# A change to a kernel

A Trainium2 kernel in raw Bass. Each change is traced through the code before it is run; then its result is given, and at the end why.

## The inputs

From the reference program:

~~~python
kernel_name = 'mk_adj_preln_d1_adj_512_03c6d8'
_drawn_inputs = setup_inputs
def setup_inputs(seed: int = 0):
    np.random.seed(seed)
    _w = jnp.asarray
    def _rec_inputs():
        import jax
        import jax.numpy as jnp
        _gk = jax.random.key(seed)
        x = 7.34e-05 + 1 * jax.random.normal(jax.random.fold_in(_gk, 1), (16, 1024, 512), jnp.float32)
        _w = (1.0 + jnp.arange(1024, dtype=jnp.float32)) ** -0.5
        _w = _w / _w.mean()
        _pij = jnp.clip(0.015625 * _w[:, None] * _w[None, :], 0.0, 1.0)
        _a = jax.random.uniform(jax.random.fold_in(_gk, 2), (1024, 1024)) < _pij
        _a = jnp.logical_or(_a, jnp.swapaxes(_a, -1, -2))
        _a = jnp.logical_or(_a, jnp.eye(1024, dtype=bool))
        _af = _a.astype(jnp.float32)
        adj = _af
        return x, adj
    x, adj = _rec_inputs()
    def _L0_gnn_setup():
        import jax, jax.numpy as jnp
        import numpy as np
        B, N, D, H = (16, 1025, 512, 8)
        LN_EPS = 1e-05
        def _make_mask(key, n):
            n_proto = n - 1
            adj = jax.random.bernoulli(key, 0.03, (n_proto, n_proto)).astype(jnp.float32)
            adj = jnp.clip(adj + adj.T + jnp.eye(n_proto, dtype=jnp.float32), 0.0, 1.0)
            mask = jnp.zeros((n, n), dtype=jnp.float32)
            mask = mask.at[0, :].set(1.0).at[:, 0].set(1.0)
            mask = mask.at[1:, 1:].set(adj)
            return mask
        key = jax.random.key(seed)
        ks = jax.random.split(key, 7)
        s = 1.0 / np.sqrt(D)
        return {'x': jax.random.normal(ks[0], (B, N, D), dtype=jnp.float32), 'w_qkv': jax.random.uniform(ks[1], (D, 3 * D), dtype=jnp.float32, minval=-s, maxval=s), 'w_proj': jax.random.uniform(ks[2], (D, D), dtype=jnp.float32, minval=-s, maxval=s), 'b_proj': jnp.zeros((D,), dtype=jnp.float32), 'ln_gamma': jnp.ones((D,), dtype=jnp.float32), 'ln_beta': jnp.zeros((D,), dtype=jnp.float32), 'attn_mask': _make_mask(ks[3], N)}
    _L0_gnn_all = _L0_gnn_setup()
    _L0_gnn_in = {k: v for k, v in _L0_gnn_all.items() if k in ('w_qkv', 'w_proj', 'b_proj', 'ln_gamma', 'ln_beta', )}
    del _L0_gnn_all
    return {
        "x": x,
        "adj": adj,
        "L0_gnn_w_qkv": _L0_gnn_in["w_qkv"],
        "L0_gnn_w_proj": _L0_gnn_in["w_proj"],
        "L0_gnn_b_proj": _L0_gnn_in["b_proj"],
        "L0_gnn_ln_gamma": _L0_gnn_in["ln_gamma"],
        "L0_gnn_ln_beta": _L0_gnn_in["ln_beta"],
    }
def setup_inputs(seed=0):
    import zlib
    import numpy as np
    out = dict(_drawn_inputs(seed))
    spreads = {'L0_gnn_b_proj': (0.0, 0.1), 'L0_gnn_ln_gamma': (1.0, 0.2), 'L0_gnn_ln_beta': (0.0, 0.1)}
    factors = {}
    for name, (base, spread) in spreads.items():
        noise = np.random.default_rng([zlib.crc32(name.encode()), seed]).standard_normal(out[name].shape)
        drawn = base * np.exp(spread * noise) if base else spread * noise
        out[name] = jnp.asarray(drawn.astype(out[name].dtype))
    for name, factor in factors.items():
        out[name] = (out[name] * factor).astype(out[name].dtype)
    return out
~~~

## The kernel

This version passes the check below. Parts that the changes do not touch are left out, as marked.

~~~python
# ... lines 1 to 3 stand in the diff
from concourse import mybir
P = 128
B, N, D = 16, 1024, 512
HEADS = 8
HD = D // HEADS
TILES = N // P
KT = D // P
PAIRS = HEADS // 2
CHUNKS = TILES // 2
SLOTS = PAIRS * TILES
# ... lines 14 to 17 left out
F16 = mybir.dt.float16
# ... lines 19 to 28 left out
H_SCALE_LOG2 = 8
W_TOP_LOG2 = 13
ATT_LOG2 = -8
OUT_OF_PSUM = 2.0 ** (ATT_LOG2 - H_SCALE_LOG2)
P_SCALE = 2.0 ** 14
# ... lines 34 to 40 stand in the diff
    (("qk", 3, 1), 0), (("qk", 3, 2), 0), (("qk", 3, 3), 0), (("v", 0, 0), 1),
    (("v", 0, 1), 1), (("qk", 0, 0), 1), (("qk", 0, 1), 1), (("v", 0, 2), 1),
    (("qk", 0, 2), 1), (("v", 0, 3), 1), (("proj", 0), 0), (("proj", 1), 0),
# ... lines 44 to 57 stand in the diff
    unit, of = SLOT[s]
# ... lines 59 to 71 stand in the diff
    with ExitStack() as ctx:
        def sb(name, shape, dt):
            return ctx.enter_context(nc.sbuf_tensor(name, shape, dt))
        def psum(name, shape, dt):
            return ctx.enter_context(nc.psum_tensor(name, shape, dt))
        def sem(name):
            return ctx.enter_context(nc.semaphore(name))
# ... lines 79 to 86 left out
        ident = sb("ident", [P, P], F32)
        ht = sb("ht", [P, 2, KT, N], F16)
        ht_hi, ht_lo = ht[:, 0], ht[:, 1]
        q_hi = sb("q_hi", [P, 2, N], F16)
        q_lo = sb("q_lo", [P, 2, N], F16)
        k_hi = sb("k_hi", [P, 2, N], F16)
        k_lo = sb("k_lo", [P, 2, N], F16)
# ... lines 94 to 108 stand in the diff
        inv_b = sb("inv_b", [P, 2, 2 * P], F32)
        o_f = sb("o_f", [P, 2, 2 * P], F32)
# ... lines 111 to 120 left out
        x_next = w_stage[:].rearrange("p k n -> p (k n)")[:, 0:TILES * D].rearrange("p (t n) -> p t n", t=TILES)
        h_rows = [h_first[:], *(x_next[:, t, :].bitcast(F16) for t in range(TILES - 1))]
        probs = (probs_even[:], w_stage[:].rearrange("p k n -> p (k n)")[:, TILES * D:].rearrange("p (h n) -> p h n", h=2))
# ... lines 124 to 130 left out
        clamped_bits = sb("clamped_bits", [P, 2], I32)
        w_scale = sb("w_scale", [P, 2], I32)
# ... lines 133 to 139 stand in the diff
        ps_o = psum("ps_o", [P, 2 * P], F32)
        ps_f = psum("ps_f", [P, HALF], F32)
        spare = [ps_f[:], *(ps_t[:, half].rearrange("p a n -> p (a n)") for half in range(2))]
        late = {2: ps_f[:], 3: ps_s[:, 0, 0:HALF], 4: ps_s[:, 0, HALF:N], 5: ps_s[:, 1, 0:HALF], 6: ps_s[:, 1, HALF:N],
# ... lines 144 to 150 left out
        x_next_loaded = [sem(f"x_next_loaded{half}") for half in range(2)]
# ... lines 152 to 157 left out
        consts_ready = sem("consts_ready")
        w_spread_out = sem("w_spread_out")
        w_prep = sem("w_prep")
        w_top_ready = sem("w_top_ready")
        w_max_ready = sem("w_max_ready")
        scale_ready = sem("scale_ready")
        w_high = sem("w_high")
        w_ready = sem("w_ready")
# ... lines 166 to 172 stand in the diff
        inv_out = sem("inv_out")
        inv_back = [sem(f"inv_back{c}") for c in range(2)]
        transposed = sem("transposed")
        pt_high = sem("pt_high")
        pt_ready = sem("pt_ready")
        heads_ready = sem("heads_ready")
# ... lines 179 to 193 left out
        h_turned = [sem(f"h_turned{t}") for t in range(TILES)]
# ... lines 195 to 206 left out
        def count(unit, b):
            if unit[0] in ("proj", "ht"):
                return b * TILES + unit[1] + 1
            if unit[0] == "qk":
                return (b * PAIRS + unit[1]) * 4 + unit[2] + 1
            return (b * 2 + unit[1]) * 4 + unit[2] + 1
        def since(eng, signal, n):
            if isinstance(n, int) and n <= 0:
                return
            eng.wait_ge(signal, n)
# ... lines 217 to 226 left out
        def run(batch):
            for b in range(B):
# ... lines 229 to 238 stand in the diff
                    sp.wait_ge(out_stored[r], 16 * stores(b, t - RING))
                elif b == 0:
                    sp.wait_ge(done["ht"], t + 1)
                else:
                    sp.wait_ge(out_stored[r], 16 * stores(b - 1, t + RING))
                sp.dma_start(xt[:, r, :], x_tiles[b * TILES + t]).then_inc(x_loaded[r], 16)
            def store(b, t):
                r = t % RING
                sp.wait_ge(out_ready, b * TILES + t + 1)
                sp.dma_start(out_tiles[b * TILES + t], xt[:, r, :]).then_inc(out_stored[r], 16)
            def turn_rows(b, t):
                sp.wait_ge(done["v"], count(("v", 1, 3), b - 1))
                sp.wait_ge(done["qk"], count(("qk", PAIRS - 1, 1 if t < TILES // 2 else 3), b - 1))
                sp.wait_ge(h_split, (b - 1) * TILES + t + 1)
# ... lines 253 to 258 stand in the diff
                sp.dma_start(inv_rows[n % 2].rearrange("r (block q) -> block r q", q=BLOCK),
                             inv_turned[:, n % 2, :]).then_inc(inv_out, 16)
            def spread_sums(n):
                sp.wait_ge(inv_out, 16 * (n + 1))
                rows = inv_rows[n % 2].rearrange("(h s) q -> h (s q)", s=2)
                since(sp, o_scaled, n - 1)
                for h in range(2):
                    sp.dma_start(inv_b[h * HD:(h + 1) * HD, n % 2, :],
                                 rows[h:h + 1, :].broadcast_to([HD, 2 * P])).then_inc(inv_back[n % 2], 16)
            def batch(b, first, last):
# ... lines 269 to 294 stand in the diff
            for k in range(KT):
                sp.dma_start(w_stage[:, k, :], w_rows[k]).then_inc(w_loaded[k], 16)
            sp.dma_start(x_first, x[0].rearrange("(t p) d -> p t d", p=P)[:, RING:TILES, :]).then_inc(x_first_loaded, 16)
            adj_rows = adj.rearrange("(t p) n -> p t n", p=P)
            for half in range(2):
                if half == 1:
                    sp.dma_start(wo_stage, w_proj.rearrange("(k p) n -> p k n", p=P)).then_inc(w_out_loaded, 16)
                tiles = slice(half * TILES // 2, (half + 1) * TILES // 2)
                sp.dma_start(adj_stage[:, tiles, :], adj_rows[:, tiles, :]).then_inc(adj_loaded[half], 16)
            for row, tile, signal in ((b_proj, bias_b, bias_loaded), (gamma, gamma_b, gamma_loaded),
# ... lines 305 to 311 stand in the diff
                sp.dma_start(out_tiles[(B - 1) * TILES + t], x_next[:, t, :]).then_inc(out_stored[t % RING], 16)
            for r in range(RING):
                sp.wait_ge(out_stored[r], 16 * stores(B - 1, RING + r))
        @block.tensor
        def _(pe):
            def scores(b, s):
                w, j = s // TILES, s % TILES
                a, rows = w % 2, slice(j * P, (j + 1) * P)
                if j == 0:
                    pe.wait_ge(read["qk"], (b * PAIRS + w) * 4 + 3)
                if j == TILES // 2:
                    pe.wait_ge(read["qk"], (b * PAIRS + w) * 4 + 4)
                since(pe, exp_ready, 2 * (b * SLOTS + s))
                for n in range(2):
                    keys = slice(n * HALF, (n + 1) * HALF)
                    for i, (q, k) in enumerate(((q_lo, k_hi), (q_hi, k_lo), (q_hi, k_hi))):
                        for h in range(2):
                            part = slice(h * HD, (h + 1) * HD)
# ... lines 330 to 348 stand in the diff
                for t in range(4 * part, 4 * part + 4):
                    for ve, pe_ in ((1, 0), (0, 1), (0, 0)):
# ... lines 351 to 357 stand in the diff
            def values_of(b, s, first):
                part = (s + 1) % 2
# ... lines 360 to 364 left out
            def split_matmuls(dst, stationary, moving, tiles):
                for k in tiles:
                    for sa, mo in ((0, 1), (1, 0), (0, 0)):
                        last = nc.tensor.matmul(dst, stationary(k, sa), moving(k, mo), start=(k == 0 and mo == 1),
# ... lines 369 to 371 left out
            def do(unit, part, parts, b, before, bank):
# ... lines 373 to 375 left out
                if kind in ("qk", "v") and part == 0:
                    first_tile, tiles = (4 * (unit[2] // 2), 4) if kind == "qk" else (2 * unit[2], 2)
# ... lines 378 to 389 left out
                elif kind == "qk":
# ... lines 391 to 393 left out
                    last = split_matmuls(bank, lambda k, e: w_[e][:, k, col:col + P],
                                         lambda k, e: h_[e][:, k, rows], tiles)
                else:
                    _, half, i = unit
                    col = 2 * D + half * 2 * P
                    for e2 in range(2 * part // parts, 2 * (part + 1) // parts):
                        rows = slice((2 * i + e2) * P, (2 * i + e2 + 1) * P)
                        last = split_matmuls(bank[:, e2 * 2 * P:(e2 + 1) * 2 * P],
# ... lines 402 to 405 left out
            def h_transposes(b, t, tile, bank):
                pe.wait_ge(h_ready, b * TILES + t + 1)
                for k in range(KT):
                    last = nc.tensor.transpose(bank[:, k * P:(k + 1) * P], tile[:, k * P:(k + 1) * P], ident[:])
                last.then_inc(done["ht"], 1)
            def batch(b, first, last):
                before = (("ht", 6), 0) if first else (SLOT[SLOTS - 1][0], b - 1)
                for s in range(SLOTS):
                    g = b * SLOTS + s
                    behind = s > 0 or not first
                    here = unit_at(s, first, last)
                    if first and s == SLOTS - 2:
# ... lines 418 to 428 stand in the diff
                    if here:
                        before = (here[0], b + here[1])
            def spread_top(matrix):
                pe.wait_ge(w_top_ready, matrix + 1)
                nc.tensor.transpose(ps_o[:, 0:P], w_spread[:], ident[:]).then_inc(w_spread_out, 1)
# ... lines 434 to 440 left out
            for k in range(KT):
                pe.wait_ge(w_ready, k + 1)
                for i in range(2):
                    do(("qk", 0, i), k, KT, 0, None, spare_qk[i])
# ... lines 445 to 453 stand in the diff
            for part in range(2):
                values(B - 1, PAIRS - 1, CHUNKS - 1, part)
            for t in range(4, TILES):
                do(("proj", t), 0, 1, B - 1, (("proj", 2), B - 1) if t == 7 else None, late[t])
        @block.vector
        def _(dve):
            def invert_sums(n):
                dve.wait_ge(exp_ready, 4 * n + 4)
                nc.vector.reciprocal(inv_sum[:, n % 2, 0:4].rearrange("p (h s) -> p s h", h=2),
                                     row_sum[:, 2 * n % RING:2 * n % RING + 2, :]).then_inc(inverted, 1)
            def turn_sums(n):
# ... lines 465 to 478 stand in the diff
                dve.wait_ge(scores_ready, g + 1)
                carry_wait()
                nc.vector.tensor_tensor_reduce(ps_s[:, h, :], ps_s[:, h, :], mask[:, j, :], score_scale[:],
                                               HUGE, ALU.add, ALU.min, neg_max[:, h:h + 1]).then_inc(masked, 1)
            def scale_heads(n):
# ... lines 484 to 490 stand in the diff
                dve.wait_ge(high["ht"], b * TILES + t + 1)
                rows = slice(t * P, (t + 1) * P)
                nc.vector.scalar_tensor_tensor(
                    out=ht_lo[:, :, rows], in0=bank.rearrange("p (k n) -> p k n", k=KT),
                    scalar=2.0 ** H_SCALE_LOG2, in1=ht_hi[:, :, rows], op0=ALU.mult,
                    op1=ALU.subtract).then_inc(read["ht"], 1)
            def take(unit, b, bank):
# ... lines 498 to 505 left out
                elif kind == "qk":
                    _, pair, i = unit
                    to, of = (q_lo, q_hi) if i % 2 else (k_lo, k_hi)
# ... lines 509 to 520 left out
            def o_statistics(t, n):
                dve.wait_ge(read["proj"], n)
                nc.vector.bn_stats(o_st[:, t % 2, :], o_t[:, t % 2, :]).then_inc(o_stats, 1)
                dve.wait_ge(o_stats, n)
                carry_wait()
                nc.vector.bn_aggr(o_mv[:, t % 2, :], o_st[:, t % 2, :]).then_inc(o_moments, 1)
            def standardise(b, t):
                n = b * TILES + t + 1
                dve.wait_ge(o_dev, n)
                since(dve, out_ready, n - 2)
                nc.vector.tensor_scalar(norm_t[:, t % 2, :], o_t[:, t % 2, :], o_mv[:, t % 2, 0:1], o_aff[:, t % 2, 1:2],
                                        ALU.subtract, ALU.mult).then_inc(o_normed, 1)
# ... lines 533 to 536 left out
            def finish_late(t):
                n = (B - 1) * TILES + t + 1
                dve.wait_ge(o_moments, n)
                since(dve, out_ready, n - 2)
                nc.vector.scalar_tensor_tensor(
                    out=norm_t[:, t % 2, :], in0=o_t[:, t % 2, :], scalar=o_mv[:, t % 2, 0:1], in1=gamma_b[:],
                    op0=ALU.subtract, op1=ALU.mult).then_inc(o_normed, 1)
                dve.wait_ge(o_normed, n)
                dve.wait_ge(o_dev, n)
                dve.wait_ge(x_plus_o, n + 2)
                nc.vector.scalar_tensor_tensor(
                    out=x_next[:, t, :], in0=norm_t[:, t % 2, :], scalar=o_aff[:, t % 2, 1:2],
                    in1=x_next[:, t, :], op0=ALU.mult, op1=ALU.add).then_inc(out_ready, 1)
            def x_statistics(b, t):
                n = b * TILES + t + 1
                first = isinstance(b, int) and b == 0
                if first and t < RING:
                    dve.wait_ge(x_loaded[t], 16)
# ... lines 555 to 561 stand in the diff
                carry_wait()
                nc.vector.bn_aggr(x_mv[:, t % 2, :], x_st[:, t % 2, :]).then_inc(x_moments, 1)
# ... lines 564 to 594 stand in the diff
                        scale(1)
                    if first and s == 7:
# ... lines 597 to 610 left out
            def scale(matrix):
# ... lines 612 to 652 left out
            prep(nc.vector.tensor_scalar(
                product_bits[:, 0:1], clamped_bits[:, 0:1], 2.0,
                -float((127 + 2 * (W_TOP_LOG2 + ATT_LOG2) + ATT_LOG2_SCALE) << MANT), ALU.mult, ALU.add))
            prep(nc.vector.tensor_scalar(score_scale[:], product_bits[:, 0:1].bitcast(F32), -1.0, None, ALU.mult))
            for i in range(3):
                take(("qk", 0, i), 0, spare_qk[i])
            dve.wait_ge(bias_loaded, 16)
            dve.wait_ge(sums_cleared, 1)
            run(batch)
# ... lines 662 to 671 stand in the diff
            finish_late(3)
            scale_heads(g // 2)
# ... lines 674 to 677 left out
        def _(act):
            def high_ht(b, t, bank):
                act.wait_ge(done["ht"], b * TILES + t + 1)
                rows = slice(t * P, (t + 1) * P)
                nc.scalar.activation(ht_hi[:, :, rows], bank.rearrange("p (k n) -> p k n", k=KT),
                                     ACT.Copy, scale=2.0 ** H_SCALE_LOG2).then_inc(high["ht"], 1)
            def high_v(unit, b, bank):
                _, half, i = unit
                act.wait_ge(done["v"], count(unit, b))
                nc.scalar.activation(v[:, half, 0, 2 * i:2 * i + 2, :], bank.rearrange("p (e n) -> p e n", e=2),
                                     ACT.Copy, scale=OUT_OF_PSUM).then_inc(high["v"], 1)
            def high_qk(unit, b, bank):
                _, pair, i = unit
                to = q_hi if i % 2 else k_hi
# ... lines 692 to 707 stand in the diff
                nc.scalar.activation(ot_hi[:, w, c * 2 * P:(c + 1) * 2 * P], o_f[:, n % 2, :],
                                     ACT.Copy).then_inc(ot_high, 1)
# ... lines 710 to 718 stand in the diff
                act.wait_ge(h_ready, n + TILES)
                if t:
                    act.wait_ge(h_split, n - 1)
                elif b > 1:
                    act.wait_ge(h_turned[0], 16 * (b - 1))
                nc.scalar.activation(h_rows[t][:, 0:D], x_next[:, t, :], ACT.Copy).then_inc(h_high, 1)
            def relu_norm(b, t):
                act.wait_ge(x_affine, b * TILES + t + 1)
                tile = ln_tile(t, isinstance(b, int) and b == 0)
                nc.scalar.activation(tile, tile, ACT.Relu,
                                     bias=x_aff[:, t % 2, 3:4], scale=x_aff[:, t % 2, 1:2]).then_inc(h_ready, 1)
# ... lines 730 to 750 stand in the diff
                        relu_norm(b + 1, STATS_AT[s - 1])
                    if first and s == 6:
                        act.wait_ge(scale_ready, 2)
                        nc.scalar.activation(wo_hi[:], wo_stage, ACT.Copy,
                                             scale=w_scale[:, 1:2].bitcast(F32)).then_inc(w_high, 1)
# ... lines 756 to 764 left out
            for k in range(KT):
                nc.scalar.activation(w_hi[:, k, :], w_stage[:, k, :], ACT.Copy,
                                     scale=w_scale[:, 0:1].bitcast(F32)).then_inc(w_high, 1)
                if k + 1 < KT:
                    high_ht(0, KT + k + 1, spare[(KT + k + 1) % len(spare)])
                if KT + k + 2 < TILES:
                    relu_norm(0, KT + k + 2)
            for i in range(3):
# ... lines 773 to 780 stand in the diff
        def _(pool):
            def x_scale_and_shift(b, t):
                n, a = b * TILES + t + 1, t % 2
                pool.wait_ge(x_moments, n)
                since(pool, h_ready, n - 2)
                nc.gpsimd.tensor_tensor(x_aff[:, a, 0:1], x_mv[:, a, 1:2], eps[:], ALU.add).then_inc(x_var, 1)
                nc.gpsimd.tensor_tensor(x_aff[:, a, 2:3], x_mv[:, a, 0:1], minus_one[:], ALU.mult).then_inc(x_neg, 1)
                pool.wait_ge(x_var, n)
                nc.gpsimd.tensor_tensor(x_aff[:, a, 1:2], x_aff[:, a, 0:1], minus_half[:], ALU.pow).then_inc(x_dev, 1)
                pool.wait_ge(x_neg, n)
                pool.wait_ge(x_dev, n)
                if b:
                    nc.gpsimd.tensor_tensor(x_aff[:, a, 1:2], x_aff[:, a, 1:2], h_scale[:], ALU.mult).then_inc(x_grown, 1)
                    pool.wait_ge(x_grown, n - TILES)
                nc.gpsimd.tensor_tensor(x_aff[:, a, 3:4], x_aff[:, a, 2:3], x_aff[:, a, 1:2],
                                        ALU.mult).then_inc(x_affine, 1)
# ... lines 797 to 800 left out
            def reciprocal_deviation(b, t):
                n, a = b * TILES + t + 1, t % 2
                pool.wait_ge(o_moments, n)
                nc.gpsimd.tensor_tensor(o_aff[:, a, 0:1], o_mv[:, a, 1:2], eps[:], ALU.add).then_inc(o_var, 1)
                pool.wait_ge(o_var, n)
                nc.gpsimd.tensor_tensor(o_aff[:, a, 1:2], o_aff[:, a, 0:1], minus_half[:], ALU.pow).then_inc(o_dev, 1)
# ... lines 807 to 810 left out
            def low_heads(n):
# ... lines 812 to 814 left out
                nc.gpsimd.tensor_tensor(ot_lo[:, w, rows], o_f[:, n % 2, :], ot_hi[:, w, rows],
                                        ALU.subtract).then_inc(ot_ready, 1)
            def low_rows(b, t):
                n = (b - 1) * TILES + t + 1
# ... lines 819 to 827 stand in the diff
                reciprocal_deviation(B - 1, t)
            def finish(b, t):
                n, r = b * TILES + t + 1, t % RING
                pool.wait_ge(o_normed, n)
                nc.gpsimd.tensor_tensor(norm_t[:, t % 2, :], norm_t[:, t % 2, :], gamma_b[:], ALU.mult).then_inc(o_gamma, 1)
                pool.wait_ge(o_gamma, n)
                pool.wait_ge(x_plus_o, n + 2)
                nc.gpsimd.tensor_tensor(xt[:, r, :], xt[:, r, :], norm_t[:, t % 2, :], ALU.add).then_inc(out_ready, 1)
# ... lines 836 to 863 stand in the diff
            nc.gpsimd.memset(inv_sum[:], 0.0).then_inc(sums_cleared, 1)
# ... lines 865 to 871 stand in the diff
                pool.wait_ge(adj_loaded[j // (TILES // 2)], 16)
                nc.gpsimd.tensor_scalar(mask[:, j, :], adj_stage[:, j, :], 0.0, MASKED, ALU.is_equal,
                                        ALU.mult).then_inc(mask_ready, 1)
# ... lines 875 to 880 stand in the diff
            begin_late(3)
            low_heads(B * SLOTS // 2 - 1)
# ... lines 883 to 898 left out
~~~

## The check

Each version is built for the chip and then run in the instruction-level simulator with its race detector on. The run must end, and the outputs must be finite and agree with the reference within bounds. A version can fail by a data race, a semaphore race, a deadlock, NaN or inf, wrong values, a read of memory that it has not written, or a refusal by the build. The simulator fills memory that was never written with NaN and refuses most reads of bytes that still belong to an earlier tile.

## Change 1, to the kernel above

~~~diff
--- before.py
+++ after.py
@@ -1,3 +1,4 @@
+import math
 from contextlib import ExitStack
 import numpy as np
 import concourse.bass as bass
@@ -34,7 +35,7 @@
 MANT = 23
 SLOT = (
     (("proj", 2), -1), (("qk", 0, 3), 0), (("proj", 3), -1), (("qk", 1, 0), 0),
-    (("proj", 4), -1), (("qk", 1, 1), 0), (("proj", 5), -1), (("qk", 1, 2), 0),
+    (("proj", 4), -1), (("qk", 1, 1), 0), (("qk", 1, 2), 0), (("proj", 5), -1),
     (("proj", 6), -1), (("qk", 1, 3), 0), (("proj", 7), -1), (("qk", 2, 0), 0),
     (("qk", 2, 1), 0), (("qk", 2, 2), 0), (("qk", 2, 3), 0), (("v", 1, 0), 0),
     (("v", 1, 1), 0), (("v", 1, 2), 0), (("v", 1, 3), 0), (("qk", 3, 0), 0),
@@ -44,14 +45,15 @@
 )
 assert len(SLOT) == SLOTS
 FIRST = (
-    (("v", 0, 0), 0), (("v", 0, 1), 0), (("v", 0, 2), 0), (("qk", 0, 3), 0), (("v", 0, 3), 0),
+    (("v", 0, 0), 0), (("v", 0, 1), 0), (("qk", 0, 3), 0), (("v", 0, 2), 0), (("v", 0, 3), 0),
     (("qk", 1, 0), 0), (("qk", 1, 1), 0), (("qk", 1, 2), 0), None, (("qk", 1, 3), 0), None,
 )
-SPLIT_AT = {14 + t: t for t in range(TILES)}
+STATS_AT = {6: 0, 12: 1, 13: 2, 14: 3, 15: 4, 16: 5, 17: 6, 18: 7}
+SPLIT_AT = {10: 0, 17: 1, 18: 2, 19: 3, 20: 4, 21: 5, 22: 6, 23: 7}
 TURN_AT = {21: (0, 1), 22: (2, 3), 23: (4,), 24: (5,), 25: (6,), 26: (7,)}
-STATS_AT = {12 + t: t for t in range(TILES)}
-LOAD_AT = {22: (0, 0), 23: (1, 0), 24: (2, 0), 25: (3, 0), 2: (4, -1), 4: (5, -1), 5: (6, -1), 7: (7, -1)}
-STORE_AT = {1: 0, 2: 1, 3: 2, 5: 3, 7: 4, 9: 5, 11: 6, 13: 7}
+NEXT_AT = {1 + t: t for t in range(TILES)}
+LOAD_AT = {22: (0, 0), 24: (1, 0), 26: (2, 0), 28: (3, 0), 4: (4, -1), 5: (5, -1), 7: (6, -1), 9: (7, -1)}
+STORE_AT = {3: 0, 4: 1, 5: 2, 7: 3, 9: 4, 12: 5, 13: 6, 15: 7}
 def unit_at(s, first, last):
     if first and s < len(FIRST):
         return FIRST[s]
@@ -59,13 +61,16 @@
     if last and of > 0:
         return None
     return unit, of
-def unit_before(s, first, last):
-    if s:
-        return unit_at(s - 1, first, last)
+def unit_ago(s, slots, first, last):
+    if s >= slots:
+        return unit_at(s - slots, first, last)
     if first:
         return None
-    unit, of = SLOT[SLOTS - 1]
+    unit, of = SLOT[SLOTS + s - slots]
     return unit, of - 1
+def proj_ago(s, slots, first, last):
+    unit = unit_ago(s, slots, first, last)
+    return (unit[0][1], unit[1]) if unit and unit[0][0] == "proj" else None
 def build(nc, x, adj, w_qkv, w_proj, b_proj, gamma, beta, out):
     x_tiles = x.rearrange("b (t p) d -> (b t) p d", p=P)
     out_tiles = out.rearrange("b (t p) d -> (b t) p d", p=P)
@@ -94,15 +99,18 @@
         v = sb("v", [P, 2, 2, TILES, 2 * P], F16)
         probs_even = sb("probs_even", [P, 2, N], F32)
         pt = sb("pt", [P, 2, 2, 2, TILES, 2 * P], F16)
+        p_half = sb("p_half", [P, 2, 2, N], F16)
         ot_hi = sb("ot_hi", [P, PAIRS, N], F16)
         ot_lo = sb("ot_lo", [P, PAIRS, N], F16)
         xt = sb("xt", [P, RING, D], F32)
         o_t = sb("o_t", [P, 2, D], F32)
         h_first = sb("h_first", [P, 2 * D], F16)
         h_scale = sb("h_scale", [P, 1], F32)
-        extra = sb("extra", [P, 7168], F16)
         norm_t = sb("norm_t", [P, 2, D], F32)
         neg_max = sb("neg_max", [P, 2], F32)
+        grown_max = sb("grown_max", [P, 2], F32)
+        log_scale = sb("log_scale", [P, 1], F32)
+        heads_scale = sb("heads_scale", [P, 1], F32)
         row_sum = sb("row_sum", [P, RING, 2], F32)
         inv_sum = sb("inv_sum", [P, 2, BLOCK], F32)
         inv_turned = sb("inv_turned", [P, 2, BLOCK], F32)
@@ -133,7 +141,7 @@
         product_bits = sb("product_bits", [P, 2], I32)
         score_scale = sb("score_scale", [P, 1], F32)
         proj_scale = sb("proj_scale", [P, 1], I32)
-        adj_stage = pt[:].rearrange("p a e h t n -> p (a e h t n)").bitcast(F32).rearrange("p (t n) -> p t n", t=TILES)
+        adj_stage = pt[:].rearrange("p c h e t n -> p (c h e t n)").bitcast(F32).rearrange("p (t n) -> p t n", t=TILES)
         inv_rows = nc.dram_tensor("inv_rows", (2, BLOCK, P), F32).ap()
         ps_s = psum("ps_s", [P, 2, N], F32)
         ps_t = psum("ps_t", [P, 2, 4, P], F32)
@@ -166,7 +174,11 @@
         mask_ready = sem("mask_ready")
         scores_ready = sem("scores_ready")
         masked = sem("masked")
+        max_grown = sem("max_grown")
         exp_ready = sem("exp_ready")
+        p_high = sem("p_high")
+        p_split = sem("p_split")
+        p_turned = [[sem(f"p_turned{e}{a}") for a in range(2)] for e in range(2)]
         sums_cleared = sem("sums_cleared")
         inverted = sem("inverted")
         inv_in_rows = sem("inv_in_rows")
@@ -229,10 +241,9 @@
                 batch(b, b == 0, b == B - 1)
         @block.sync
         def _(sp):
-            def load_x_next(b, half):
-                tiles = slice(half * TILES // 2, (half + 1) * TILES // 2)
-                x_rows = x[b].rearrange("(t p) d -> p t d", p=P)
-                sp.dma_start(x_next[:, tiles, :], x_rows[:, tiles, :]).then_inc(x_next_loaded[half], 16)
+            def load_x_next(b, t):
+                x_rows = x[b].rearrange("(t p) d -> t p d", p=P)
+                sp.dma_start(x_next[:, t, :], x_rows[t]).then_inc(x_next_loaded[t // (TILES // 2)], 16)
             def load_res(b, t):
                 r = t % RING
                 if t >= RING:
@@ -253,6 +264,14 @@
                 rows = slice(t * P, (t + 1) * P)
                 sp.dma_start(ht[:].rearrange("p e k n -> p (e k) n")[:, :, rows], h_rows[t],
                              transpose=True).then_inc(h_turned[t], 16)
+            def turn_probs(g, e):
+                n, a = g // 2, g % 2
+                sp.wait_ge(p_split if e else p_high, g + 1)
+                if n < 2:
+                    sp.wait_ge(mask_ready, TILES // 2 * (n + 1))
+                since(sp, heads_ready, n - 1)
+                sp.dma_start(pt[:, n % 2, 0, e, :, a * P:(a + 1) * P], p_half[:, a, e, :],
+                             transpose=True).then_inc(p_turned[e][a], 16)
             def send_sums(n):
                 sp.wait_ge(inv_in_rows, n + 1)
                 since(sp, inv_back[n % 2], 32 * (n // 2))
@@ -269,26 +288,30 @@
                 if first:
                     sp.wait_ge(w_ready, KT)
                 for s in range(SLOTS):
+                    g = b * SLOTS + s
+                    n = g // 2 - 1
+                    if g:
+                        turn_probs(g - 1, 0)
+                    if n >= 0 and s % 2 == 0:
+                        send_sums(n)
+                    if n >= 0 and s % 2 == 1:
+                        spread_sums(n)
+                    if g:
+                        turn_probs(g - 1, 1)
+                    if s in TURN_AT and not last:
+                        for t in TURN_AT[s]:
+                            turn_rows(b + 1, t)
+                    if s == 1 and not first:
+                        for t in range(TILES):
+                            sp.wait_ge(h_turned[t], 16 * b)
+                    if s in NEXT_AT:
+                        load_x_next(b if last else b + 1, NEXT_AT[s])
                     if s in STORE_AT and not first:
                         store(b - 1, STORE_AT[s])
                     if s in LOAD_AT:
                         t, of = LOAD_AT[s]
                         if not (first and of < 0 or last and of == 0):
                             load_res(b + of, t)
-                    if s == 2:
-                        if not first:
-                            for t in range(TILES):
-                                sp.wait_ge(h_turned[t], 16 * b)
-                        for half in range(2):
-                            load_x_next(b if last else b + 1, half)
-                    n = (b * SLOTS + s) // 2 - 1
-                    if n >= 0 and s % 2 == 1:
-                        spread_sums(n)
-                    if s in TURN_AT and not last:
-                        for t in TURN_AT[s]:
-                            turn_rows(b + 1, t)
-                    if n >= 0 and s % 2 == 0:
-                        send_sums(n)
             for t in range(RING):
                 sp.dma_start(xt[:, t, :], x_tiles[t]).then_inc(x_loaded[t], 16)
             w_rows = w_qkv.rearrange("(k p) n -> k p n", p=P)
@@ -305,7 +328,9 @@
                                       (beta, beta_b, beta_loaded)):
                 sp.dma_start(tile[:], row.rearrange("(a n) -> a n", a=1).broadcast_to([P, D])).then_inc(signal, 16)
             run(batch)
+            turn_probs(B * SLOTS - 1, 0)
             send_sums(B * SLOTS // 2 - 1)
+            turn_probs(B * SLOTS - 1, 1)
             spread_sums(B * SLOTS // 2 - 1)
             for t in range(TILES):
                 sp.wait_ge(out_ready, (B - 1) * TILES + t + 1)
@@ -330,19 +355,21 @@
                             last = nc.tensor.matmul(ps_s[:, h, keys], q[part, a, rows], k[part, a, keys],
                                                     start=(i == 0), stop=(i == 2))
                 last.then_inc(scores_ready, 1)
-            def transposes(g, h):
-                m = 2 * g + h
-                pe.wait_ge(exp_ready, m + 1)
+            def transposes(g):
+                pe.wait_ge(exp_ready, 2 * g + 2)
                 for half in range(2):
-                    since(pe, pt_ready, 2 * m - 1 + half)
+                    since(pe, pt_ready, 2 * g - 1 + half)
                     for i in range(4):
                         t = half * 4 + i
-                        last = nc.tensor.transpose(ps_t[:, half, i, :], probs[g % 2][:, h, t * P:(t + 1) * P], ident[:])
+                        last = nc.tensor.transpose(ps_t[:, half, i, :], probs[g % 2][:, 1, t * P:(t + 1) * P], ident[:])
                     last.then_inc(transposed, 1)
             def values(b, w, c, part):
                 n = (b * PAIRS + w) * CHUNKS + c
                 if part == 0:
-                    pe.wait_ge(pt_ready, 8 * (n + 1))
+                    pe.wait_ge(pt_ready, 4 * (n + 1))
+                    for e in range(2):
+                        for a in range(2):
+                            pe.wait_ge(p_turned[e][a], 16 * (n + 1))
                     since(pe, o_scaled, n)
                 if c == 0 and w % 2 == 0:
                     pe.wait_ge(read["v"], (b * 2 + w // 2) * 4 + 2 * part + 2)
@@ -351,7 +378,7 @@
                         for h in range(2):
                             col = (w % 2) * P + h * HD
                             last = nc.tensor.matmul(ps_o[h * HD:(h + 1) * HD, :], v[:, w // 2, ve, t, col:col + HD],
-                                                    pt[:, c % 2, pe_, h, t, :], start=(t == 0 and ve == 1),
+                                                    pt[:, c % 2, h, pe_, t, :], start=(t == 0 and ve == 1),
                                                     stop=(t == TILES - 1 and ve == pe_))
                 if part == 1:
                     last.then_inc(heads_ready, 1)
@@ -418,11 +445,9 @@
                         pe.wait_ge(w_ready, KT + 1)
                     scores(b, s)
                     if behind:
-                        transposes(g - 1, 0)
+                        transposes(g - 1)
                     if here:
                         do(here[0], 0, 1, b + here[1], before, ps_f[:])
-                    if behind:
-                        transposes(g - 1, 1)
                     if first and s == 2:
                         spread_top(1)
                     values_of(b, s, first)
@@ -445,9 +470,8 @@
             do(("qk", 0, 2), 0, 1, 0, None, spare_qk[2])
             run(batch)
             g = B * SLOTS - 1
-            transposes(g, 0)
+            transposes(g)
             do(("proj", 2), 0, 1, B - 1, (("proj", 1), B - 1), late[2])
-            transposes(g, 1)
             values(B - 1, PAIRS - 1, CHUNKS - 2, 1)
             pe.wait_ge(exp_ready, 2 * B * SLOTS)
             do(("proj", 3), 0, 1, B - 1, None, late[3])
@@ -465,14 +489,14 @@
                 dve.wait_ge(inverted, n + 1)
                 since(dve, inv_out, 16 * (n - 1))
                 nc.vector.transpose(inv_turned[:, n % 2, :], inv_sum[:, n % 2, :]).then_inc(inv_in_rows, 1)
-            def low_transposed(g, h, j, chunk):
-                c, col = j // 2 % 2, j % 2 * P
+            def low_transposed(g):
+                c, col = g // 2 % 2, g % 2 * P
                 for half in range(2):
                     tiles = slice(half * 4, half * 4 + 4)
-                    dve.wait_ge(pt_high, 2 * (2 * g + h) + half + 1)
+                    dve.wait_ge(pt_high, 2 * g + half + 1)
                     nc.vector.scalar_tensor_tensor(
-                        out=pt[:, c, 1, h, tiles, col:col + P], in0=ps_t[:, half, :, :], scalar=P_SCALE,
-                        in1=pt[:, c, 0, h, tiles, col:col + P], op0=ALU.mult, op1=ALU.subtract).then_inc(pt_ready, 1)
+                        out=pt[:, c, 1, 1, tiles, col:col + P], in0=ps_t[:, half, :, :], scalar=P_SCALE,
+                        in1=pt[:, c, 1, 0, tiles, col:col + P], op0=ALU.mult, op1=ALU.subtract).then_inc(pt_ready, 1)
             def mask_and_max(g, h, j, first_window):
                 if first_window and h == 0:
                     dve.wait_ge(mask_ready, j + 1)
@@ -484,7 +508,7 @@
                 dve.wait_ge(heads_ready, n + 1)
                 dve.wait_ge(inv_back[n % 2], 32 * (n // 2 + 1))
                 since(dve, ot_ready, n - 1)
-                nc.vector.scalar_tensor_tensor(out=o_f[:, n % 2, :], in0=ps_o[:], scalar=1.0 / P_SCALE,
+                nc.vector.scalar_tensor_tensor(out=o_f[:, n % 2, :], in0=ps_o[:], scalar=heads_scale[:],
                                                in1=inv_b[:, n % 2, :], op0=ALU.mult,
                                                op1=ALU.mult).then_inc(o_scaled, 1)
             def low_ht(b, t, bank):
@@ -555,7 +579,7 @@
                 elif first:
                     dve.wait_ge(x_first_loaded, 16)
                 else:
-                    dve.wait_ge(x_next_loaded[t // (TILES // 2)], 16 * b)
+                    dve.wait_ge(x_next_loaded[t // (TILES // 2)], 16 * (TILES // 2) * (b - 1) + 16 * (t % (TILES // 2) + 1))
                 since(dve, x_affine, n - 2)
                 nc.vector.bn_stats(x_st[:, t % 2, :], ln_tile(t, first)).then_inc(x_stats, 1)
                 dve.wait_ge(x_stats, n)
@@ -564,31 +588,25 @@
             def batch(b, first, last):
                 for s in range(SLOTS):
                     g = b * SLOTS + s
-                    here, prior = unit_at(s, first, last), unit_before(s, first, last)
-                    behind = s > 0 or not first
-                    j, chunk = (s - 1) % TILES, b * (SLOTS // 2) + (s - 1) // 2
+                    here = unit_at(s, first, last)
+                    prior, two_ago = proj_ago(s, 1, first, last), proj_ago(s, 2, first, last)
                     if s % 2 and g >= 5:
                         scale_heads((g - 5) // 2)
+                    if s % 2 == 0 and g >= 2:
+                        invert_sums(g // 2 - 1)
+                        turn_sums(g // 2 - 1)
                     mask_and_max(g, 0, s % TILES, first and s < TILES)
-                    if behind:
-                        low_transposed(g - 1, 0, j, chunk)
                     mask_and_max(g, 1, s % TILES, first and s < TILES)
+                    if g:
+                        low_transposed(g - 1)
+                    if two_ago:
+                        standardise(b + two_ago[1], two_ago[0])
+                    if prior:
+                        o_statistics(prior[0], (b + prior[1]) * TILES + prior[0] + 1)
+                    if s in STATS_AT and not last:
+                        x_statistics(b + 1, STATS_AT[s])
                     if here:
                         take(here[0], b + here[1], ps_f[:])
-                    if here and here[0][0] == "proj":
-                        o_statistics(here[0][1], count(here[0], b + here[1]))
-                    if last and prior and prior[0] == ("proj", 0):
-                        finish_late(0)
-                    elif prior and prior[0][0] == "proj":
-                        standardise(b + prior[1], prior[0][1])
-                    if s in STATS_AT and not last:
-                        x_statistics(b + 1, STATS_AT[s])
-                    if s % 2 == 0 and g >= 2:
-                        invert_sums(g // 2 - 1)
-                    if behind:
-                        low_transposed(g - 1, 1, j, chunk)
-                    if s % 2 == 0 and g >= 2:
-                        turn_sums(g // 2 - 1)
                     if first and s == 1:
                         spread_largest(1, wo_stage.rearrange("p k n -> p (k n)"))
                     if first and s == 2:
@@ -662,10 +680,11 @@
             g = B * SLOTS - 1
             invert_sums(g // 2)
             turn_sums(g // 2)
-            low_transposed(g, 0, TILES - 1, g // 2)
+            low_transposed(g)
+            o_statistics(1, (B - 1) * TILES + 2)
+            finish_late(0)
             finish_late(1)
             take_late(2)
-            low_transposed(g, 1, TILES - 1, g // 2)
             scale_heads(g // 2 - 1)
             finish_late(2)
             take_late(3)
@@ -692,16 +711,24 @@
                 rows = slice(i // 2 * HALF, (i // 2 + 1) * HALF)
                 act.wait_ge(done["qk"], count(unit, b))
                 nc.scalar.activation(to[:, pair % 2, rows], bank, ACT.Copy, scale=OUT_OF_PSUM).then_inc(high["qk"], 1)
-            def copy_transposed(g, h, j, chunk):
-                if j % 2 == 0 and h == 0:
-                    since(act, heads_ready, chunk - 1)
-                    if isinstance(chunk, int) and chunk < 2:
-                        act.wait_ge(mask_ready, TILES // 2 * (chunk + 1))
-                c, col = j // 2 % 2, j % 2 * P
+            def copy_transposed(g):
+                n, col = g // 2, g % 2 * P
+                if g % 2 == 0:
+                    since(act, heads_ready, n - 1)
+                if n < 2:
+                    act.wait_ge(mask_ready, TILES // 2 * (n + 1))
                 for half in range(2):
-                    act.wait_ge(transposed, 2 * (2 * g + h) + half + 1)
-                    nc.scalar.activation(pt[:, c, 0, h, half * 4:half * 4 + 4, col:col + P], ps_t[:, half, :, :],
+                    act.wait_ge(transposed, 2 * g + half + 1)
+                    nc.scalar.activation(pt[:, n % 2, 1, 0, half * 4:half * 4 + 4, col:col + P], ps_t[:, half, :, :],
                                          ACT.Copy, scale=P_SCALE).then_inc(pt_high, 1)
+            def grow_max(g):
+                act.wait_ge(masked, 2 * g + 1)
+                nc.scalar.activation(grown_max[:, g % 2:g % 2 + 1], neg_max[:, 0:1], ACT.Identity,
+                                     bias=log_scale[:]).then_inc(max_grown, 1)
+            def high_probs(g):
+                act.wait_ge(exp_ready, 2 * g + 1)
+                since(act, p_turned[0][g % 2], 16 * (g // 2))
+                nc.scalar.activation(p_half[:, g % 2, 0, :], probs[g % 2][:, 0, :], ACT.Copy).then_inc(p_high, 1)
             def high_heads(n):
                 w, c = n // CHUNKS % PAIRS, n % CHUNKS
                 act.wait_ge(o_scaled, n + 1)
@@ -710,9 +737,13 @@
             def exponential(g, h):
                 m = 2 * g + h
                 act.wait_ge(masked, m + 1)
-                since(act, transposed, 2 * (m - 4) + 2)
+                if h == 0:
+                    act.wait_ge(max_grown, g + 1)
+                    since(act, p_split, g - 1)
+                else:
+                    since(act, transposed, 2 * (g - 1))
                 nc.scalar.activation(probs[g % 2][:, h, :], ps_s[:, h, :], ACT.Exp,
-                                     bias=neg_max[:, h:h + 1], scale=-1.0,
+                                     bias=neg_max[:, 1:2] if h else grown_max[:, g % 2:g % 2 + 1], scale=-1.0,
                                      accum_out=row_sum[:, g % RING, h:h + 1]).then_inc(exp_ready, 1)
             def high_rows(b, t):
                 n = (b - 1) * TILES + t + 1
@@ -730,21 +761,19 @@
             def batch(b, first, last):
                 for s in range(SLOTS):
                     g = b * SLOTS + s
-                    behind = s > 0 or not first
-                    j, chunk = (s - 1) % TILES, b * (SLOTS // 2) + (s - 1) // 2
                     if s % 2 and g >= 5:
                         high_heads((g - 5) // 2)
-                    if behind:
-                        copy_transposed(g - 1, 0, j, chunk)
-                    exponential(g, 0)
+                    if g:
+                        copy_transposed(g - 1)
+                    grow_max(g)
+                    for h in range(2):
+                        exponential(g, h)
                     here = unit_at(s, first, last)
                     if here and here[0][0] == "qk":
                         high_qk(here[0], b + here[1], ps_f[:])
                     if here and here[0][0] == "v":
                         high_v(here[0], b + here[1], ps_f[:])
-                    exponential(g, 1)
-                    if behind:
-                        copy_transposed(g - 1, 1, j, chunk)
+                    high_probs(g)
                     if s in SPLIT_AT and not last:
                         high_rows(b + 1, SPLIT_AT[s])
                     if s - 1 in STATS_AT and not last:
@@ -773,8 +802,7 @@
                 high_qk(("qk", 0, i), 0, spare_qk[i])
             run(batch)
             g = B * SLOTS - 1
-            for h in range(2):
-                copy_transposed(g, h, TILES - 1, g // 2)
+            copy_transposed(g)
             for n in (g // 2 - 1, g // 2):
                 high_heads(n)
         @block.gpsimd
@@ -819,9 +847,13 @@
                 pool.wait_ge(h_high, n)
                 nc.gpsimd.tensor_tensor(h_rows[t][:, D:2 * D], x_next[:, t, :], h_rows[t][:, 0:D],
                                         ALU.subtract).then_inc(h_split, 1)
+            def low_probs(g):
+                pool.wait_ge(p_high, g + 1)
+                since(pool, p_turned[1][g % 2], 16 * (g // 2))
+                nc.gpsimd.tensor_tensor(p_half[:, g % 2, 1, :], probs[g % 2][:, 0, :], p_half[:, g % 2, 0, :],
+                                        ALU.subtract).then_inc(p_split, 1)
             def begin(b, t):
                 add_beta(b, t)
-                reciprocal_deviation(b, t)
                 add_o(b * TILES + t + 1, xt[:, t % RING, :], t % 2)
             def begin_late(t):
                 add_o((B - 1) * TILES + t + 1, x_next[:, t, :], t % 2)
@@ -836,28 +868,33 @@
             def batch(b, first, last):
                 for s in range(SLOTS):
                     g = b * SLOTS + s
+                    prior, two_ago, four_ago = (proj_ago(s, slots, first, last) for slots in (1, 2, 4))
+                    if g:
+                        low_probs(g - 1)
                     if s % 2 and g >= 5:
                         low_heads((g - 5) // 2)
-                    prior = unit_before(s, first, last)
-                    two_ago = unit_before(s - 1, first, last) if s else None if first else (SLOT[SLOTS - 2][0], -1)
-                    if last and prior and prior[0] == ("proj", 0):
+                    if two_ago:
+                        reciprocal_deviation(b + two_ago[1], two_ago[0])
+                    if s - 1 in STATS_AT and not last:
+                        x_scale_and_shift(b + 1, STATS_AT[s - 1])
+                    if s - 1 in SPLIT_AT and not last:
+                        low_rows(b + 1, SPLIT_AT[s - 1])
+                    if last and prior == (0, 0):
                         begin_late(0)
-                    elif prior and prior[0][0] == "proj":
-                        begin(b + prior[1], prior[0][1])
-                    if two_ago and two_ago[0][0] == "proj":
-                        finish(b + two_ago[1], two_ago[0][1])
-                    if s in STATS_AT and not last:
-                        x_scale_and_shift(b + 1, STATS_AT[s])
-                    if s in SPLIT_AT and not last:
-                        low_rows(b + 1, SPLIT_AT[s])
+                    elif prior:
+                        begin(b + prior[1], prior[0])
+                    if four_ago:
+                        finish(b + four_ago[1], four_ago[0])
                     if s in STATS_AT and last:
                         t = STATS_AT[s]
-                        pool.wait_ge(x_next_loaded[t // (TILES // 2)], 16 * B)
+                        pool.wait_ge(x_next_loaded[t // (TILES // 2)],
+                                     16 * (TILES // 2) * (B - 1) + 16 * (t % (TILES // 2) + 1))
                         nc.gpsimd.tensor_tensor(x_next[:, t, :], x_next[:, t, :], beta_b[:],
                                                 ALU.add).then_inc(x_plus_beta, 1)
             nc.gpsimd.memset(ident[:], 0.0).then_inc(zeroed, 1)
             for tile, value in ((minus_half, -0.5), (minus_one, -1.0), (eps, EPS),
-                                (h_scale, 2.0 ** H_SCALE_LOG2)):
+                                (h_scale, 2.0 ** H_SCALE_LOG2), (log_scale, math.log(P_SCALE)),
+                                (heads_scale, 1.0 / P_SCALE)):
                 nc.gpsimd.memset(tile[:], value).then_inc(consts_ready, 1)
             for a in range(2):
                 nc.gpsimd.memset(o_t[:, a, :], 0.0).then_inc(x_plus_o, 1)
@@ -865,7 +902,8 @@
             pool.wait_ge(zeroed, 1)
             nc.gpsimd.affine_select(out=ident[:], in_=ident[:], compare_op=ALU.not_equal, fill=1.0, base=0,
                                     pattern=[[-1, P]], channel_multiplier=1).then_inc(ident_ready, 1)
-            pool.wait_ge(consts_ready, 4)
+            pool.wait_ge(consts_ready, 6)
+            nc.gpsimd.memset(heads_scale[0:HD], 1.0).then_inc(consts_ready, 1)
             for t in range(TILES):
                 x_scale_and_shift(0, t)
             for j in range(TILES):
@@ -875,6 +913,7 @@
             pool.wait_ge(beta_loaded, 16)
             pool.wait_ge(gamma_loaded, 16)
             run(batch)
+            low_probs(B * SLOTS - 1)
             begin_late(1)
             begin_late(2)
             low_heads(B * SLOTS // 2 - 2)
~~~

### Trace

1. Diff, in order.
 - `import math`. SLOT swaps proj 5 to slot 7 and qk 1,2 to slot 6. FIRST is reordered. STATS_AT, SPLIT_AT, NEXT_AT, LOAD_AT and STORE_AT are retimed.
 - `unit_ago` and `proj_ago` replace `unit_before`.
 - SBUF: adds `p_half` (8192 B), `grown_max`, `log_scale`, `heads_scale`; drops `extra` (14336 B). The `pt` axes become (c, h, e, t, n).
 - Semaphores: adds `max_grown`, `p_high`, `p_split`, four `p_turned`.
 - SP: `load_x_next` per tile, eight DMAs on two semaphores; `turn_probs` by transposing DMA; batch reordered.
 - PE: `transposes` only for head 1; `values` waits on `p_turned`; index swap.
 - DVE: `low_transposed` for head 1, `heads_scale`, new x_next count, new order.
 - ACT: `copy_transposed`, `grow_max`, `high_probs`, exp bias.
 - Pool: `low_probs`, reordered steps, six constants plus a rewrite of `heads_scale[0:HD]`.

2. Space and names. SBUF shrinks by about 6 KiB. The printed lines show no use of `extra`; the left-out ones cannot be judged. Seven semaphores are added to a total that the printed lines do not give.

3. Arithmetic. Are the two heads scaled alike? Head 0 takes exp(score - max + ln 2^14), so probabilities and `row_sum` both carry 2^14, and its scale is 1.0 on partitions 0..63. Head 1 has an unscaled sum, `P_SCALE` in the copy, and 1/P_SCALE on 64..127. Output rows `h * HD` match those partitions. The largest value, 16384, fits fp16. Closed.

4. Constants. Who orders `log_scale` and `heads_scale`? Pool waits `consts_ready, 6` before rewriting the half tile. Its masks follow in its queue, DVE waits `mask_ready, j + 1`, and ACT waits `masked`. The Trainium skill says each Q7 core serves its queue FIFO and an instruction completes when all eight are done, so a later Pool completion covers the rewrite. Closed.

5. Transposing DMA. Source `p_half[:, a, e, :]` is [128, 1024] fp16; destination is [128, 8, 128], the form `turn_rows` uses. Column offset 256 B is 32-byte aligned. Both transposing users sit on SP, which the skill counts as one stream. Closed.

6. `p_half` reuse. At g=2 `high_probs` waits `p_turned[0][0]` at 16, the end of turn 0. Pool's read of the same half by `low_probs(0)` is behind `since(act, p_split, g - 1)` = 1 in exponential(2, 0). `low_probs(2)` waits `p_turned[1][0]` at 16. So turns g and g+2, sharing a semaphore, are never in flight together. At g=511 the waits are 16*255. Closed.

7. `pt` reuse. For g=4, n=2, `since(sp, heads_ready, n - 1)` waits 1, chunk 0 consumed. PE reads chunk n after `pt_ready` 4(n+1) and all four `p_turned` at 16(n+1); for n=255 these are 1024 and 4096. `adj_stage` overlaps: chunk 0 is 16384 B, four adjacency tiles, and the wait is `mask_ready` 4; chunk 1 waits 8. Closed.

8. Scores, probs and maxima. `neg_max` is rewritten after `scores_ready` g+1, whose matmuls waited `exp_ready` 2g, which follows `grow_max(g-1)`. `probs` head 1 is freed by `transposed` 2(g-1). `grown_max` is rewritten by `grow_max(g+2)` after `masked` 2g+5, which follows `scores_ready` g+3 and so `exp_ready` 2g+4. Closed.

9. Projection pipeline. proj 0 at slot 30: statistics 31, standardise and deviation 0, finish 2, store 3. proj 7 at slot 10: 11, 12, 14, 15. `standardise(2)` in DVE slot 2 waits finish(0) in Pool slot 2; that finish needs `o_normed` from DVE slot 0. No cycle. Take of proj 2 at slot 0 writes `o_t[0]` after standardise(0) in the same DVE slot. Load 4 at slot 4 needs store 0 at slot 3, and Pool begins proj 4 in slot 5. Closed.

10. Last batch. proj 0 at slot 30 gives statistics and `begin_late(0)` at slot 31. Statistics for proj 1 come after the loop, then `finish_late(0)` and `finish_late(1)`; `begin_late(1)` supplies the deviation. No cycle appears.

11. SP as a serial queue. At g=2 SP waits `p_high` 2, `inv_in_rows` 1, then `p_split` 2. These come from ACT slot 1, DVE slot 2's head and Pool slot 2's head. PE slot 3 needs the result. `spread_sums` at g=2n+3 waits `o_scaled` n-1, made in DVE slot 2n+1. No cycle.

12. Row splits. `high_rows(1)` at slot 17 overwrites `x_next[0]` after `h_split` from Pool slot 11. Turns at 21..26 follow splits finished by Pool slot 24. Next loads wait on all `h_turned` at slot 1. Closed.

13. x_next loads. Writer: `sp.dma_start(x_next[:, t, :], x_rows[t]).then_inc(x_next_loaded[t // (TILES // 2)], 16)`. Reader: `dve.wait_ge(x_next_loaded[t // (TILES // 2)], 16 * (TILES // 2) * (b - 1) + 16 * (t % (TILES // 2) + 1))`. By hand for b=1: t=0 waits 16, t=1 32, t=2 48, t=3 64 on semaphore 0; for b=15, t=0 waits 64*14+16 = 912. The last batch's Pool wait at t=0 is 64*15+16 = 976. Totals agree with the loads issued.

14. Does 16 mean that tile 0 landed? Loads 0, 1, 2, 3 are issued at SP slots 1, 2, 3, 4, all to `x_next_loaded[0]`; DVE waits for tile 0 in slot 6. Between load 0 and load 1 SP waits on `p_high`, sums and `p_split`, none of which follows load 0's completion, and `load_x_next` has no wait itself. So loads 0 and 1 may be in flight together on one semaphore. The skill's DMA page says that such a wait may pass on a later DMA's increments and that one issuing queue does not complete in FIFO order. Unless something else orders it, load 1's 16 can meet the wait meant for load 0, and `bn_stats` would read `x_next[:, 0, :]` under its write.

15. Does anything else order it? The `x_affine` wait before that read concerns earlier tiles. Only the t=3 and t=7 waits demand the full 64. The old code had one DMA per half per batch, waited at its full count. `inv_back` has two DMAs but is waited at 32. The new intermediate waits ask for less than the half's full count.

16. Weighing. The new transpose path and its buffers close through `p_turned`, `p_split` and `heads_ready`. The fault is the intermediate wait on a semaphore shared by DMAs in flight; a detector should meet it at batch 0's statistics for batch 1, first as a wait that different increments can satisfy, with the data race behind it. Timing alone would usually give right values, so a pass is possible only if the detector treats one queue's DMAs as ordered. Forecast: semaphore race.

Verdict before the run: it fails with a semaphore race (chance of passing: 17 in 100).

### Result

The version failed with a data race.

~~~text
PsumBankConflict: PSUM bank conflict (core 0): PE WRITE(ps_o) and the earlier DVE READ(ps_o) both use PSUM bank 6, partitions 0-31, and nothing orders them: the earlier instruction is DVE instruction #67 and engine PE is only synchronized with DVE instructions through #66.
Prior Instruction I-42209 : DVE TensorReduce wait:S[w_spread_out]>=2 out=[dt.float32@w_all_set+1:[[2, 128], [1, 1]]] in=[dt.float32@ps_o_set:[[256, 128], [1, 128]]] op=AluOpType.max axis=AxisListType.X  update:S[w_max_ready]++1
Current Instruction I-6432 :  PE Matmult wait:S[v_read]>=2 out=[dt.float32@ps_o_set:[[256, 64], [1, 256]]] in=[dt.float16@pt_set:[[16384, 128], [1, 256]], dt.float16@v_set+2048:[[8192, 128], [1, 64]]] start_tensor_calc=True stop_tensor_calc=False tile_size=(128, 64) tile_position=(0, 0) 
~~~

## Trying a fix

The message sets PE's first `ps_o` matmul, which waits `v_read` at 2, against DVE #67, the reduction of `ps_o` behind `w_spread_out` 2. That wait matches `spread_top(1)`, so #67 is likely in `scale(1)`, at the tail of DVE slot 2. PE starts chunk 0 in slot 3 behind `pt_ready` 4, made by `low_transposed(1)` earlier in slot 2. The old `transposes(2, 1)` also waited `pt_ready` 9 and 10, made in DVE slot 3 after `scale(1)`; the shortened `transposes` loses that cover. PE must wait for matrix 1's reduction. `scale_ready` 2, ACT's printed wait for that scale, serves without the unknown count of `w_max_ready`. Step 14 also names loads sharing `x_next_loaded`; both readers are given the half's full count.

~~~diff
--- before.py
+++ after.py
@@ -451,4 +451,6 @@
                     if first and s == 2:
                         spread_top(1)
+                    if first and s == 3:
+                        pe.wait_ge(scale_ready, 2)
                     values_of(b, s, first)
                     if here:
@@ -580,5 +582,5 @@
                     dve.wait_ge(x_first_loaded, 16)
                 else:
-                    dve.wait_ge(x_next_loaded[t // (TILES // 2)], 16 * (TILES // 2) * (b - 1) + 16 * (t % (TILES // 2) + 1))
+                    dve.wait_ge(x_next_loaded[t // (TILES // 2)], 16 * (TILES // 2) * b)
                 since(dve, x_affine, n - 2)
                 nc.vector.bn_stats(x_st[:, t % 2, :], ln_tile(t, first)).then_inc(x_stats, 1)
@@ -888,6 +890,5 @@
                     if s in STATS_AT and last:
                         t = STATS_AT[s]
-                        pool.wait_ge(x_next_loaded[t // (TILES // 2)],
-                                     16 * (TILES // 2) * (B - 1) + 16 * (t % (TILES // 2) + 1))
+                        pool.wait_ge(x_next_loaded[t // (TILES // 2)], 16 * (TILES // 2) * B)
                         nc.gpsimd.tensor_tensor(x_next[:, t, :], x_next[:, t, :], beta_b[:],
                                                 ALU.add).then_inc(x_plus_beta, 1)
~~~

`scale(1)` needs only PE slot 2, so the wait in PE slot 3 makes no cycle and puts every `ps_o` matmul after the reduction, provided the left-out body signals `scale_ready` after it. Loads 0 to 3 are issued by SP slot 4 and 4 to 7 by slot 8, before the statistics at 6 and 15, so 64 per batch and 64 * 16 at the end are reachable. The untested transposing path could still hide another fault. Chance of passing: 70 in 100.

The patched version failed with a data race.

~~~text
RaceCondition: Single-core race (core 0)
READ(xt) without proper synchronization with prior op WRITE(xt) which is Pool instruction #2209, but this READ is only synchronized with Pool instructions through #2205.
Prior Instruction I-68523 :  PL TensorTensor wait:S[x_loaded1]>=496 out=[dt.float32@xt_set+512:[[2048, 128], [1, 512]]] in=[dt.float32@xt_set+512:[[2048, 128], [1, 512]], dt.float32@beta_b_set:[[512, 128], [1, 512]]] op=AluOpType.add  update:S[x_plus_beta]++1
Current Instruction I-68526 :  PL TensorTensor wait:S[x_plus_beta]>=118 out=[dt.float32@xt_set+512:[[2048, 128], [1, 512]]] in=[dt.float32@xt_set+512:[[2048, 128], [1, 512]], dt.float32@o_t_set+512:[[1024, 128], [1, 512]]] op=AluOpType.add  update:S[x_plus_o]++1
~~~

### A second try, on top of the first

The first try's pair is gone: the run reached the last batch, where another fault shows. Pool adds `o_t` to tile 5 of batch 14 after waiting `x_plus_beta` 118, or 14 * 8 + 6, yet is synchronized only through #2205, not #2209, the beta addition of that tile. The count assumes that beta additions signal in tile order. In batch 15 proj 5, 6 and 7 of batch 14 begin in Pool slots 8, 9 and 11. The change moves `STATS_AT` tile 0 from slot 12 to 6, and the last batch reuses the table to add beta to `x_next`. That addition makes the count 118 in slot 6, one early. The `x_next` additions must all follow slot 11. Slots 12 to 19 restore their old times and leave the retimed statistics alone.

~~~diff
--- before.py
+++ after.py
@@ -888,6 +888,6 @@
                     if four_ago:
                         finish(b + four_ago[1], four_ago[0])
-                    if s in STATS_AT and last:
-                        t = STATS_AT[s]
+                    if last and 12 <= s < 12 + TILES:
+                        t = s - 12
                         pool.wait_ge(x_next_loaded[t // (TILES // 2)], 16 * (TILES // 2) * B)
                         nc.gpsimd.tensor_tensor(x_next[:, t, :], x_next[:, t, :], beta_b[:],
~~~

Batch 14 now reaches `x_plus_beta` 120 in Pool slot 11, and the eight `x_next` additions carry it from 121 to 128, so each tile's count follows its own addition. SP issues all last loads by slot 8, before slot 12, so no wait there closes a cycle. `begin_late(0)` in slot 31 still comes later. What remains is the unrun tail, whose late projections and changed statistics order could hide another race. Chance of passing: 82 in 100.

The patched version passed the check.

The passing run confirms that both reported pairs are ordered; the patched version was not run on a chip. The patch cures both faults. It gives up PE's start on chunk 0 before `scale(1)` ends, and the statistics' start on each tile as it lands. "every `ps_o` matmul" is too wide: slot 2's transpose comes before the reduction. The place of that reduction and of `scale_ready`'s signal was guessed from left-out lines. No run tested the `x_next_loaded` hunks alone.

## Why change 1 failed

The Trainium skill's PSUM page decides: two engines may not touch one bank and quadrant unordered. Before the change, a wait meant for `ps_t` protected `ps_o` in passing. On a chip an overlap raises `PSUM_COLLISION`, and the reader mostly gets wrong data, here a maximum behind the projection's scale; how often it happens is not run. For the second fault, a wait for less than all the signals that may have come by then proves one tile's signal only if signals come in the counted order.

The trace in hindsight. No step checked which other instructions use `ps_o`. Step 1 listed PE's `transposes` as "only for head 1", and step 7 checked the new `pt_ready` counts for `pt` alone. The waits lost with `transposes(g - 1, 1)` were never listed, though `spread_top` is printed with its write to `ps_o[:, 0:P]`.

Steps 14 to 16 named the shared `x_next_loaded` semaphore. The code has it, and by the DMA page's warning such a count alone does not show that its tile has landed. The first run stopped before any batch 1 statistics, and both later runs had full-count waits. Step 16's forecast of a semaphore race was false, and so was its claim that this wait is the fault to be reported.

Step 4's closure fits the passing run, whose printed lines have no wait for a seventh `consts_ready`. Steps 9 and 10 followed the projections and the last batch but passed over the second user of `STATS_AT`, whose additions share `x_plus_beta` with the residual tiles. So step 9's "Closed" was false for tiles 5 to 7 of batch 14. The recounted totals in steps 2, 6, 7, 11 and 13 hold.

To carry over. When a change removes or lowers a wait on a shared progress count, list every other buffer that the wait ordered in passing, including one-time setup uses of a PSUM bank, and find for each the wait that now covers its last reader. When it retimes a table, recheck every user of the table and the order in which they signal a shared count.
